# A change to a kernel

A Trainium2 kernel in Tile for eight cores. Each change is traced through the code before it is run; then its result is given, and at the end why.

## The inputs

From the reference program:

~~~python
kernel_name = 'mk_seq_preln_d1_jaxref_r8_66da82'
_drawn_inputs = setup_float32
def setup_float32(seed: int=0):
    np.random.seed(seed)
    _w = jnp.asarray
    def _L0_attn_setup():
        import jax, jax.numpy as jnp
        import numpy as np
        key = jax.random.key(0)
        ks = jax.random.split(key, 6)
        Bsz, S, H, N = (4, 512, 128, 32)
        return {'x': jax.random.normal(ks[0], (Bsz, S, H), jnp.float32), 'A': jax.random.normal(ks[1], (N, N), jnp.float32) * 0.01, 'Bm': jax.random.normal(ks[2], (N, N), jnp.float32) * 0.01, 'C': jax.random.normal(ks[3], (H, N), jnp.float32) * 0.01, 'D': jnp.full((H,), 0.01, jnp.float32), 'W_in': jax.random.normal(ks[4], (N, H), jnp.float32) / np.sqrt(H).astype(np.float32), 'b_in': jnp.zeros((N,), jnp.float32)}
    _L0_attn_in = _L0_attn_setup()
    def _L0_ffn_setup():
        import jax, jax.numpy as jnp
        import numpy as np
        D_MODEL = 128
        NUM_EXPERTS = 8
        HIDDEN = 512
        TOP_K = 2
        key = jax.random.key(0)
        ks = jax.random.split(key, 6)
        x = jax.random.normal(ks[0], (2, 128, D_MODEL), dtype=jnp.float32)
        gate_w = jax.random.normal(ks[1], (NUM_EXPERTS, D_MODEL), dtype=jnp.float32) * (1.0 / np.sqrt(D_MODEL))
        w1 = jax.random.normal(ks[2], (NUM_EXPERTS, HIDDEN, D_MODEL), dtype=jnp.float32) * (1.0 / np.sqrt(D_MODEL))
        b1 = jax.random.normal(ks[3], (NUM_EXPERTS, HIDDEN), dtype=jnp.float32) * 0.01
        w2 = jax.random.normal(ks[4], (NUM_EXPERTS, D_MODEL, HIDDEN), dtype=jnp.float32) * (1.0 / np.sqrt(HIDDEN))
        b2 = jax.random.normal(ks[5], (NUM_EXPERTS, D_MODEL), dtype=jnp.float32) * 0.01
        return {'x': x, 'gate_w': gate_w, 'w1': w1, 'b1': b1, 'w2': w2, 'b2': b2}
    _L0_ffn_in = _L0_ffn_setup()
    _d = {'L0_attn_x': _L0_attn_in['x'], 'L0_attn_A': _L0_attn_in['A'], 'L0_attn_Bm': _L0_attn_in['Bm'], 'L0_attn_C': _L0_attn_in['C'], 'L0_attn_D': _L0_attn_in['D'], 'L0_attn_W_in': _L0_attn_in['W_in'], 'L0_attn_b_in': _L0_attn_in['b_in'], 'L0_ffn_gate_w': _L0_ffn_in['gate_w'], 'L0_ffn_w1': _L0_ffn_in['w1'], 'L0_ffn_b1': _L0_ffn_in['b1'], 'L0_ffn_w2': _L0_ffn_in['w2'], 'L0_ffn_b2': _L0_ffn_in['b2']}
    _x0 = _d['L0_attn_x']
    _d['L0_attn_x'] = jax.random.normal(jax.random.fold_in(jax.random.key(0), 1), (16, 256, 128), dtype=_x0.dtype)
    del _x0
    return _d
def setup_float32(seed=0):
    import zlib
    import numpy as np
    out = dict(_drawn_inputs(seed))
    spreads = {'L0_attn_D': (0.009999999776482582, 0.6), 'L0_attn_b_in': (0.0, 0.8)}
    factors = {'L0_attn_A': 8.0,
     'L0_attn_Bm': 3.528,
     'L0_attn_C': 3.329,
     'L0_attn_W_in': 3.179,
     'L0_ffn_b1': 8.0,
     'L0_ffn_b2': 8.0}
    for name, (base, spread) in spreads.items():
        noise = np.random.default_rng([zlib.crc32(name.encode()), seed]).standard_normal(out[name].shape)
        drawn = base * np.exp(spread * noise) if base else spread * noise
        out[name] = jnp.asarray(drawn.astype(out[name].dtype))
    for name, factor in factors.items():
        out[name] = (out[name] * factor).astype(out[name].dtype)
    return out
def setup_inputs():
    return {k: jnp.asarray(v).astype(jnp.bfloat16) for k, v in setup_float32(0).items()}
~~~

## The kernel

This version passes the check below.

~~~python
import math
import concourse.bass as bass
from concourse import mybir
from concourse.masks import make_identity
from concourse.libnrt import (
    PhysicalAddress,
    get_dma_mask_from_physical,
    logical_to_physical_core_id,
)
CORES = ("core_a", "core_b", "hbm")
BF = mybir.dt.bfloat16
F32 = mybir.dt.float32
ACTF = mybir.ActivationFunctionType
ALU = mybir.AluOpType
POOL = mybir.EngineType.Pool
ORDERED = {mybir.EngineType.PE, mybir.EngineType.Activation, mybir.EngineType.DVE, mybir.EngineType.Pool}
EPS = 1e-5
def input_shard_spec():
    return {"L0_attn_x": (CORES, None, None)}
def kernel(tc, ins, outs):
    nc = tc.nc
    V, S, T, G = nc.vector, nc.scalar, nc.tensor, nc.gpsimd
    x_in = ins["L0_attn_x"]
    out = outs[0]
    x_view = x_in.rearrange("s (c j) d -> (s c) j d", j=4)
    out_view = out.rearrange("(r s) (c j) d -> (s c) r j d", s=2, j=4)
    groups = [list(range(8))]
    with (
        tc.tile_pool(name="const", bufs=1) as cp,
        tc.tile_pool(name="work", bufs=1) as wp,
        tc.tile_pool(name="hs", bufs=3) as hp,
        tc.tile_pool(name="ps", bufs=1, space=bass.MemoryType.PSUM) as pp,
    ):
        x = cp.tile([128, 4, 128], BF, name="x")
        XR = cp.tile([128, 512], BF, name="XR")
        W1T = cp.tile([128, 8, 512], BF, name="W1T")
        W2T = cp.tile([128, 4, 8, 128], BF, name="W2T")
        PA = cp.tile([32, 32], BF, name="PA")
        wi = cp.tile([32, 128], BF, name="wi")
        wic = cp.tile([128, 128], BF, name="wic")
        bm = cp.tile([32, 32], BF, name="bm")
        bi = cp.tile([32, 1], BF, name="bi")
        bip = cp.tile([128, 1], BF, name="bip")
        rmb = cp.tile([128, 1], BF, name="rmb")
        cn = cp.tile([128, 128], BF, name="cn")
        gn = cp.tile([128, 128], BF, name="gn")
        b1n = cp.tile([32, 128], BF, name="b1n")
        b2d = cp.tile([128, 4, 128], BF, name="b2d")
        nc.sync.dma_start(out=PA[:], in_=ins["L0_attn_A"][:, :])
        nc.scalar.dma_start(out=x[:], in_=x_view)
        nc.sync.dma_start(out=wi[:], in_=ins["L0_attn_W_in"][:, :])
        nc.sync.dma_start_transpose(out=XR[:], in_=x_in.rearrange("s t d -> (s t) d"))
        nc.sync.dma_start(out=bi[:], in_=ins["L0_attn_b_in"][:].unsqueeze(1))
        w1v = ins["L0_ffn_w1"].rearrange("e h d -> (e h) d")
        w2v = ins["L0_ffn_w2"].rearrange("e d h -> (e d) h")
        for a, b in ((0, 2), (2, 5), (5, 8)):
            nc.sync.dma_start_transpose(
                out=W1T[:, a:b, :].rearrange("d e h -> d (e h)"), in_=w1v[512 * a : 512 * b, :]
            )
            nc.sync.dma_start_transpose(
                out=W2T[:, :, a:b, :].rearrange("p c e d -> p c (e d)"), in_=w2v[128 * a : 128 * b, :]
            )
        def ps_s(shape, dt=F32, name="s"):
            return pp.tile(shape, dt, name=name, tag="s", bufs=2)
        def ps_h(shape, dt=F32, name="hh"):
            return pp.tile(shape, dt, name=name, tag="h", bufs=4)
        warm = cp.tile([128, 1], F32, name="warm")
        epst = cp.tile([128, 1], F32, name="epst")
        euler = cp.tile([128, 4], F32, name="euler")
        def powers(n, name):
            return cp.tile([128, n, 32], BF, name=name)
        TW = powers(8, "TW")
        TR = powers(5, "TR")
        TS = powers(6, "TS")
        TQ = powers(8, "TQ")
        TV = powers(4, "TV")
        PB = powers(8, "PB")
        PX = powers(5, "PX")
        PR = powers(5, "PR")
        T8 = powers(4, "T8")
        ones = cp.tile([128, 128], BF, name="ones")
        sel = cp.tile([128, 128], BF, name="sel")
        cen = cp.tile([128, 128], BF, name="cen")
        gc = cp.tile([128, 2, 8], BF, name="gc")
        ident = cp.tile([128, 128], BF, name="ident")
        pieces = (slice(0, 2), slice(2, 4))
        parts = [(0, (1, 8)), (1, (1, 3)), (1, (3, 7)), (1, (7, 8))]
        recv = [cp.tile([128, r1 - r0, 2, 128], BF, name="recv%d" % i) for i, (_, (r0, r1)) in enumerate(parts)]
        bmT = cp.tile([128, 32], BF, name="bmT")
        bmT4 = cp.tile([128, 4, 32], BF, name="bmT4")
        gT = cp.tile([128, 8], BF, name="gT")
        CT = cp.tile([128, 136], BF, name="CT")
        BD = cp.tile([128, 4, 136], BF, name="BD")
        b1T = cp.tile([128, 8, 4], F32, name="b1T")
        bB = cp.tile([128, 1], F32, name="bB")
        U = cp.tile([128, 4, 32], BF, name="U")
        UT = cp.tile([128, 2, 64], BF, name="UT")
        QP = cp.tile([128, 4, 4, 32], BF, name="QP")
        QD = cp.tile([128, 7, 32], BF, name="QD")
        E = cp.tile([128, 2, 64], BF, name="E")
        cwb = cp.tile([128, 128], BF, name="cwb")
        XRv = XR[:].rearrange("d (sc j) -> d j sc", j=4)
        P1 = PA[:]
        order = tc.manual_schedule(engines=ORDERED)
        order.__enter__()
        G.dma_start(out=bm[:], in_=ins["L0_attn_Bm"][:, :])
        make_identity(nc, ident[:])
        V.memset(warm[:], 1.0)
        V.memset(ones[:], 1.0)
        for t in (TW, PX, PB, T8, TR, bmT, wic, rmb, epst, cn, gn, sel):
            V.memset(t[:], EPS if t is epst else 0.0)
        V.memset(sel[32:33, :], 1.0)
        G.memset(bip[:], 0.0)
        for dst in (TW[0:32, 4, :], PB[0:32, 0, :]):
            G.tensor_copy(out=dst, in_=ident[0:32, 0:32])
        G.dma_start(out=cn[:, 0:32], in_=ins["L0_attn_C"][:, :])
        G.dma_start(out=cn[:, 32:33], in_=ins["L0_attn_D"][:].unsqueeze(1))
        S.activation(out=warm[:], in_=warm[:], func=ACTF.Sqrt)
        S.dma_start(out=gn[0:8, :], in_=ins["L0_ffn_gate_w"][:, :])
        def fill(n, w=4, alloc=ps_h):
            p = alloc([128, 128 * w], name="fill")
            for _ in range(n):
                T.matmul(
                    p[:].rearrange("a (w b) -> a w b", w=w), ones[:],
                    ones[:].unsqueeze(1).to_broadcast([128, w, 128]), start=True, stop=True,
                )
        def step(parts):
            ps = []
            for dst, lhsT, rhs, n, eng in parts:
                p = ps_h([lhsT.shape[-1], n, 32], name="pw")
                T.matmul(p[:], lhsT, rhs, start=True, stop=True)
                ps.append(p)
            def evict(i):
                dst, _, _, _, eng = parts[i]
                if eng is S:
                    S.copy(out=dst, in_=ps[i][0:32])
                else:
                    V.tensor_copy(out=dst, in_=ps[i][0:32])
            return evict
        st1 = wp.tile([128, 4, 6], F32, name="st1")
        mv1 = wp.tile([128, 4, 2], F32, name="mv1")
        rs1 = wp.tile([128, 4], F32, name="rs1")
        wjunk = wp.tile([32, 128], F32, name="wjunk")
        rmean = wp.tile([32, 1], F32, name="rmean")
        Vp = wp.tile([128, 32], BF, name="Vp")
        yl = [pp.tile([128, 2, 136], F32, name="yl", tag="y", bufs=2) for _ in range(2)]
        def four(t, i):
            return t[:, i : i + 4, :].rearrange("m j n -> m (j n)")
        def warmup(n):
            for _ in range(n):
                T.matmul(yl[1][:, 0, 0:128], ones[:], ones[:], start=True, stop=True)
        V.transpose(out=TW[0:32, 3, :], in_=P1)
        for t in (TS, TQ, TV, PR):
            V.memset(t[:], 0.0)
        T_ = TW[0:32]
        warmup(17)
        ev = step([(PX[0:32, 0:1], T_[:, 3, :], PA[:].unsqueeze(1), 1, S), (T_[:, 2:3], P1, T_[:, 3:4], 1, V)])
        warmup(3)
        ev(0)
        ev(1)
        ev = step([
            (PB[0:32, 1:2], four(TW, 2), PX[:, 0:1], 1, S), (TW[0:32, 0:2], four(PX, 0), TW[:, 2:4], 2, S),
        ])
        T.matmul(yl[0][:, :, 0:128], ident[:], x[:, 0:2, :], start=True, stop=False)
        warmup(2)
        V.bn_stats(out=st1[:, 0, :], in_=x[:, 0, :])
        ev(0)
        ev(1)
        S.activation(out=wjunk[:], in_=wi[:], func=ACTF.Copy, scale=-1.0 / 128.0, accum_out=rmean[:])
        V.transpose(out=bmT[0:32, :], in_=bm[:])
        V.tensor_copy(out=wic[0:32, :], in_=wi[:])
        V.bn_stats(out=st1[:, 1, :], in_=x[:, 1, :])
        G.tensor_copy(out=TR[0:32, 0, :], in_=TW[0:32, 3, :])
        G.tensor_scalar(out=cen[:], in0=ident[:], scalar1=-1.0 / 128.0, scalar2=None, op0=ALU.add)
        G.tensor_copy(out=TS[0:32, 0, :], in_=TW[0:32, 3, :])
        ev = step([
            (PB[0:32, 2:3], four(TW, 0), PB[:, 1:2], 1, S), (T8[0:32, 0:1], four(PB, 1), TW[:, 0:1], 1, S),
        ])
        vps = ps_s([128, 32])
        T.matmul(vps[:], wic[:], bmT[:], start=True, stop=False)
        warmup(3)
        V.bn_stats(out=st1[:, 2, :], in_=x[:, 2, :])
        V.tensor_copy(out=rmb[0:32, :], in_=rmean[:])
        ev(0)
        ev(1)
        V.bn_stats(out=st1[:, 3, :], in_=x[:, 3, :])
        for j in range(4):
            V.bn_aggr(out=mv1[:, j, :], in_=st1[:, j, :])
        ev = step([
            (PB[0:32, 3:5], four(T8, 0), PB[:, 1:3], 2, V), (TR[0:32, 1:2], four(PB, 2), T8[:, 0:1], 1, S),
        ])
        T.matmul(vps[:], rmb[:].to_broadcast([128, 128]), bmT[:], start=False, stop=True)
        gps = ps_h([128, 8])
        T.matmul(gps[:], gn[:], ident[:, 0:8], start=True, stop=True)
        ev(1)
        ev(0)
        S.activation(out=rs1[:], in_=mv1[:, :, 1], func=ACTF.Sqrt, bias=epst[:], scale=1.0)
        V.tensor_copy(out=Vp[:], in_=vps[:])
        S.copy(out=gT[:], in_=gps[:])
        warmup(2)
        T.matmul(yl[1][:, :, 0:128], ident[:], x[:, 2:4, :], start=True, stop=False)
        ev = step([
            (PX[0:32, 1:2], four(TR, 1), PB[:, 4:5], 1, S), (TS[0:32, 1:3], four(PB, 4), TR[:, 0:2], 2, V),
        ])
        wps = ps_s([128, 4, 32])
        for j in range(4):
            T.matmul(wps[:, j, :], XRv[:, j, :], Vp[:], start=True, stop=True)
        gcb = ps_h([128, 8])
        T.matmul(gcb[:], cen[:], gT[:], start=True, stop=True)
        qps = ps_h([128, 4, 32])
        T.matmul(qps[:], TW[:, 1:5, :].rearrange("m j n -> m (j n)"), PB[:, 0:4, :], start=True, stop=True)
        ev(0)
        V.reciprocal(out=rs1[:], in_=rs1[:])
        ev(1)
        V.tensor_tensor(out=U[:], in0=wps[:], in1=rs1[:].unsqueeze(2).to_broadcast([128, 4, 32]), op=ALU.mult)
        G.tensor_copy(out=bmT4[:], in_=bmT[:].unsqueeze(1).to_broadcast([128, 4, 32]))
        G.tensor_copy(out=TQ[0:32, 0, :], in_=TW[0:32, 3, :])
        G.tensor_copy(out=PR[0:32, 0, :], in_=ident[0:32, 0:32])
        G.memset(E[:], 0.0)
        G.memset(QD[:, 4:7], 0.0)
        G.tensor_copy(out=bip[0:32, :], in_=bi[:])
        G.tensor_copy(out=TQ[0:32, 1, :], in_=TS[0:32, 1, :])
        G.memset(b2d[:], 0.0)
        G.memset(cwb[:], 0.0)
        G.memset(euler[:], math.e)
        p6 = [ps_h([128, 3, 32]), ps_h([128, 40])]
        T.matmul(p6[0][:], four(PX, 1), TS[:, 0:3], start=True, stop=True)
        T.matmul(p6[1][:, 0:32], four(TS, 2), PX[:, 1, :], start=True, stop=True)
        bbp = ps_s([128, 1])
        T.matmul(bbp[:], bmT4[:].rearrange("p j n -> p (j n)"), bip[:], start=True, stop=True)
        cps = ps_h([128, 128], BF)
        T.transpose(out=cps[:], in_=cn[:], identity=ident[:])
        tps = ps_s([128, 128], BF)
        T.transpose(out=tps[:], in_=U[:].rearrange("p j n -> p (j n)"), identity=ident[:])
        def qp_ev(i):
            S.copy(
                out=QP[:, 2 * i : 2 * i + 2], in_=qps[:, 2 * i : 2 * i + 2, :].unsqueeze(2).to_broadcast([128, 2, 4, 32])
            )
        qp_ev(0)
        V.tensor_copy(out=gc[:, 0, :], in_=gcb[:])
        V.tensor_copy(out=bB[:], in_=bbp[:])
        V.tensor_copy(out=TQ[0:32, 2:5, :], in_=p6[0][0:32])
        V.tensor_tensor(out=gc[:, 1, :], in0=gcb[:], in1=gc[:, 0, :], op=ALU.subtract)
        S.copy(out=PR[0:32, 1, :], in_=p6[1][0:32, 0:32])
        qp_ev(1)
        S.copy(out=CT[:, 0:128], in_=cps[:])
        V.tensor_scalar(
            out=UT[:].rearrange("k s c -> k (s c)"), in0=tps[:], scalar1=bB[:], scalar2=None, op0=ALU.add
        )
        p7 = ps_h([128, 5, 32])
        T.matmul(p7[:, 4, :], four(TQ, 4), PR[:, 1, :], start=True, stop=True)
        T.matmul(p7[:, 0:4, :], four(PR, 1), TQ[:, 0:4, :], start=True, stop=True)
        S.copy(out=PR[0:32, 2, :], in_=p7[0:32, 4, :])
        S.copy(out=TV[0:32], in_=p7[0:32, 0:4, :])
        cgp = ps_s([128, 8])
        for i in range(2):
            T.matmul(cgp[:], cn[:], gc[:, i, :], start=i == 0, stop=i == 1)
        S.copy(out=CT[:, 128:136], in_=cgp[:])
        sp1 = [ps_s([128, 64]), ps_h([128, 64])]
        for sq in range(2):
            for k in range(4):
                T.matmul(
                    sp1[sq][:, k:64], QP[:, k].rearrange("p q n -> p (q n)"), UT[:, sq, 0 : 64 - k],
                    start=k == 0, stop=k == 3,
                )
        G.dma_start(out=b1n[:], in_=ins["L0_ffn_b1"].rearrange("e (hc p) -> (e hc) p", p=128))
        for j in range(4):
            G.dma_start(out=b2d[8 * j : 8 * j + 8, j, :], in_=ins["L0_ffn_b2"][:, :])
        for q in range(4):
            for sq, eng in ((0, V.tensor_copy), (1, S.copy)):
                eng(out=E[32 * q : 32 * q + 32, sq, 4 * q : 64], in_=sp1[sq][32 * q : 32 * q + 32, 0 : 64 - 4 * q])
        dps = ps_h([128, 4, 32])
        T.matmul(dps[:, 0:3, :], four(TQ, 0), PR[:, 0:3], start=True, stop=True)
        T.matmul(dps[:, 3, :], four(TV, 0), PR[:, 2, :], start=True, stop=True)
        V.tensor_copy(out=QD[:, 0:4], in_=dps[:])
        gps_ = []
        for q in range(2):
            gp = ps_h([128, 2, 136])
            for jj in range(2):
                j = 2 * q + jj
                T.matmul(
                    gp[:, jj, :], four(TW, 4 - j), CT[:],
                    start=True, stop=True,
                )
            gps_.append(gp)
        S.copy(out=BD[:, 0:2, :], in_=gps_[0][:])
        V.tensor_copy(out=BD[:, 2:4, :], in_=gps_[1][:])
        sp2 = ps_s([128, 2, 64])
        for m in range(4):
            T.matmul(
                sp2[:, :, 16 * m + 1 : 64], four(QD, m), E[:, :, 0 : 63 - 16 * m], start=m == 0, stop=m == 3
            )
        V.tensor_tensor(out=UT[0:32, :, 1:64], in0=sp2[0:32, :, 1:64], in1=UT[0:32, :, 1:64], op=ALU.add)
        for h in range(2):
            for jj in range(2):
                for i in range(2):
                    T.matmul(yl[h][:, jj, 128:136], XRv[:, 2 * h + jj, :], gc[:, i, :], start=False, stop=False)
            T.matmul(
                yl[h][:], sel[:], CT[:].unsqueeze(1).to_broadcast([128, 2, 136]), start=False, stop=False,
            )
            T.matmul(
                yl[h][:], UT[:].rearrange("k s c -> k (s c)"), BD[:, 2 * h : 2 * h + 2, :],
                start=False, stop=True,
            )
        b1p = ps_h([128, 32], BF)
        T.transpose(out=b1p[:], in_=b1n[:], identity=ident[0:32, 0:32])
        fill(14, 1)
        st2 = wp.tile([128, 4, 6], F32, name="st2")
        mv2 = wp.tile([128, 4, 2], F32, name="mv2")
        rs2 = wp.tile([128, 4], F32, name="rs2")
        xn = [wp.tile([128, 128], BF, name="xn%d" % j) for j in range(4)]
        XN = wp.tile([128, 4, 128], BF, name="XN")
        def stats(h):
            for jj in range(2):
                V.bn_stats(out=st2[:, 2 * h + jj, :], in_=yl[h][:, jj, 0:128])
        def aggr(j0, j1):
            for j in range(j0, j1):
                V.bn_aggr(out=mv2[:, j, :], in_=st2[:, j, :])
        def root(h):
            hs_ = slice(2 * h, 2 * h + 2)
            S.activation(out=rs2[:, hs_], in_=mv2[:, hs_, 1], func=ACTF.Sqrt, bias=epst[:], scale=1.0)
        def recip(h):
            hs_ = slice(2 * h, 2 * h + 2)
            V.reciprocal(out=rs2[:, hs_], in_=rs2[:, hs_])
        def norm(j):
            V.tensor_scalar(
                out=xn[j][:], in0=yl[j // 2][:, j % 2, 0:128], scalar1=mv2[:, j, 0:1],
                scalar2=rs2[:, j : j + 1], op0=ALU.subtract, op1=ALU.mult,
            )
        nb2 = wp.tile([128, 4], F32, name="nb2")
        def shift(j):
            V.scalar_tensor_tensor(
                out=nb2[:, j : j + 1], in0=mv2[:, j, 0:1], scalar=-1.0, in1=rs2[:, j : j + 1],
                op0=ALU.mult, op1=ALU.mult,
            )
        def norm_act(j):
            S.activation(
                out=xn[j][:], in_=acc[:, j, :], func=ACTF.Identity, bias=nb2[:, j : j + 1], scale=rs2[:, j : j + 1]
            )
        def turn(h):
            tp2 = ps_s([128, 2, 128], BF)
            for jj in range(2):
                T.transpose(out=tp2[:, jj, :], in_=xn[2 * h + jj][:], identity=ident[:])
            return tp2
        def put(h, tp2):
            V.tensor_copy(out=XN[:, 2 * h : 2 * h + 2, :], in_=tp2[:])
        acl = wp.tile([128, 4, 136], F32, name="acl")
        acc, logit = acl[:, :, 0:128], acl[:, :, 128:136]
        stats(0)
        aggr(0, 1)
        aggr(1, 2)
        root(0)
        S.copy(out=acl[:, 0:2, :], in_=yl[0][:])
        stats(1)
        S.copy(out=acl[:, 2:4, :], in_=yl[1][:])
        recip(0)
        aggr(2, 4)
        root(1)
        shift(1)
        norm(0)
        norm_act(1)
        recip(1)
        shift(3)
        norm(2)
        norm_act(3)
        S.copy(out=b1T[:].rearrange("p e c -> p (e c)"), in_=b1p[:])
        tp = turn(0)
        fill(4, 1)
        put(0, tp)
        m8 = wp.tile([128, 4, 8], F32, name="m8")
        is1 = wp.tile([128, 4, 8], F32, name="is1")
        is2 = wp.tile([128, 4, 8], F32, name="is2")
        dl = wp.tile([128, 4], F32, name="dl")
        p1 = wp.tile([128, 4], F32, name="p1")
        p2 = wp.tile([128, 4], F32, name="p2")
        cw = wp.tile([128, 4, 8], F32, name="cw")
        def wide(v):
            return v.unsqueeze(2).to_broadcast([128, 4, 8])
        def gate_a():
            for j in range(4):
                V.max(out=m8[:, j, :], in_=logit[:, j, :])
            V.tensor_tensor(out=dl[:], in0=m8[:, :, 1], in1=m8[:, :, 0], op=ALU.subtract)
        def gate_b():
            V.tensor_tensor(out=dl[:], in0=dl[:], in1=rs2[:], op=ALU.mult)
            G.tensor_tensor(out=p2[:], in0=euler[:], in1=dl[:], op=ALU.pow)
        def gate_m(k, dst):
            V.tensor_tensor(
                out=dst[:], in0=logit, in1=m8[:, :, k : k + 1].to_broadcast([128, 4, 8]), op=ALU.is_ge
            )
        def gate_c():
            V.tensor_scalar(out=p1[:], in0=p2[:], scalar1=1.0, scalar2=None, op0=ALU.add)
            gate_m(0, is1)
        def gate_d():
            V.reciprocal(out=p1[:], in_=p1[:])
            gate_m(1, is2)
        def gate_e():
            V.tensor_tensor(out=p2[:], in0=p2[:], in1=p1[:], op=ALU.mult)
            V.tensor_tensor(out=is1[:], in0=is1[:], in1=wide(p1[:]), op=ALU.mult)
            V.tensor_tensor(out=is2[:], in0=is2[:], in1=wide(p2[:]), op=ALU.mult)
            V.tensor_tensor(out=cw[:], in0=is1[:], in1=is2[:], op=ALU.max)
            G.tensor_copy(out=cwb[:, 0:32], in_=cw[:].rearrange("p j e -> p (j e)"))
        cT = wp.tile([128, 128], BF, name="cT")
        def b2_a():
            ctp = pp.tile([128, 128], BF, name="ctp", tag="y", bufs=2)
            T.transpose(out=ctp[:], in_=cwb[:], identity=ident[:])
            V.tensor_copy(out=cT[:], in_=ctp[:])
        def b2_b():
            b2p = pp.tile([128, 4, 128], F32, name="b2p", tag="y", bufs=2)
            T.matmul(b2p[:], cT[:], b2d[:], start=True, stop=True)
            V.tensor_tensor(out=acc, in0=b2p[:], in1=acc, op=ALU.add)
        ob = [cp.tile([128, p.stop - p.start, 128], BF, name="ob%d" % i) for i, p in enumerate(pieces)]
        place = {j: (i, j - p.start) for i, p in enumerate(pieces) for j in range(p.start, p.stop)}
        def ps_y(shape, dt=F32, name="yy"):
            return pp.tile(shape, dt, name=name, tag="y", bufs=2)
        def up_mm(e, js, banks=None, after={}):
            n = len(js)
            hs = hp.tile([128, 4, 128 * n], BF, name="hs", tag="hs%d" % n, bufs=4 if n == 2 else 3)
            h = []
            for hc, bank in enumerate(banks or (ps_h, ps_h, ps_h, ps_y)):
                h.append(bank([128, 128 * n], name="h"))
                T.matmul(
                    h[hc][:], W1T[:, e, 128 * hc : 128 * hc + 128], XN[:, js[0] : js[-1] + 1, :], start=True, stop=True,
                )
                if hc in after:
                    after[hc]()
            return hs, h
        def up_ev(e, hs, h, hc, eng):
            bias = b1T[:, e, hc : hc + 1]
            if eng is S:
                S.activation(out=hs[:, hc, :], in_=h[hc][:], func=ACTF.Relu, bias=bias)
            else:
                V.tensor_scalar(out=hs[:, hc, :], in0=h[hc][:], scalar1=bias, scalar2=0.0, op0=ALU.add, op1=ALU.max)
        def up(e, js, dve=3, banks=None):
            hs, h = up_mm(e, js, banks)
            for hc in range(4):
                up_ev(e, hs, h, hc, V if hc == dve else S)
            return hs
        def down_mm(e, js, hs, base=0, bank=ps_s):
            o = bank([128, len(js), 128], name="o")
            for jj, j in enumerate(js):
                for hc in range(4):
                    T.matmul(
                        o[:, jj, :], hs[:, hc, 128 * (j - base) : 128 * (j - base) + 128], W2T[:, hc, e, :],
                        start=hc == 0, stop=hc == 3,
                    )
            return o
        def down_ev(e, js, o):
            for jj, j in enumerate(js):
                i, k = place[j]
                V.scalar_tensor_tensor(
                    out=ob[i][:, k, :] if e == 7 else acc[:, j, :], in0=o[:, jj, :],
                    scalar=cw[:, j, e : e + 1], in1=acc[:, j, :], op0=ALU.mult, op1=ALU.add,
                )
        def down_last(e, js, hs, base):
            o = [ps_h([128, 1, 128], name="ol") for _ in js]
            for hc in (0, 1, 3, 2):
                for jj, j in enumerate(js):
                    T.matmul(
                        o[jj][:, 0, :], hs[:, hc, 128 * (j - base) : 128 * (j - base) + 128], W2T[:, hc, e, :],
                        start=hc == 0, stop=hc == 2,
                    )
            for jj, j in enumerate(js):
                down_ev(e, [j], o[jj])
        def down(e, js, hs, base=0):
            down_ev(e, js, down_mm(e, js, hs, base))
        lo, hi, al = [0, 1], [2, 3], [0, 1, 2, 3]
        gate_a()
        h0l, t0l = up_mm(0, lo, [ps_h] * 4, {0: lambda: put(1, turn(1))})
        gate_b()
        h0h, t0h = up_mm(0, hi, [ps_y, ps_y, ps_s, ps_s])
        for hc in range(3):
            up_ev(0, h0l, t0l, hc, S)
        up_ev(0, h0l, t0l, 3, V)
        up_ev(0, h0h, t0h, 0, S)
        up_ev(0, h0h, t0h, 1, V)
        up_ev(0, h0h, t0h, 2, S)
        up_ev(0, h0h, t0h, 3, V)
        h1, t1 = up_mm(1, al, [ps_h] * 4)
        for hc in (0, 1, 3):
            up_ev(1, h1, t1, hc, S)
        gate_c()
        gate_d()
        gate_e()
        up_ev(1, h1, t1, 2, V)
        def first():
            o = [down_mm(0, lo, h0l), down_mm(0, hi, h0h, 2)]
            down_ev(0, lo, o[0])
            down_ev(0, hi, o[1])
        h2, t2 = up_mm(2, al, [ps_y, ps_h, ps_h, ps_h], {0: first})
        for hc in range(4):
            up_ev(2, h2, t2, hc, V if hc == 3 else S)
        down_ev(1, al, down_mm(1, al, h1, bank=ps_y))
        b2_a()
        h3 = up(3, al, banks=[ps_h, ps_h, ps_h, ps_s])
        down(2, al, h2)
        b2_b()
        pid = nc.sync.partition_id()
        with tc.collective(replica_groups=groups, shared_outs=[r[:] for r in recv], sems=4) as cc:
            def send(hf):
                js = pieces[hf]
                for arm in tc.SwitchCoreId([POOL]):
                    rank = arm.logical % 8
                    base = arm.logical - rank
                    phys = [
                        logical_to_physical_core_id(base + r, arm.node_id_4, trn_type="TRN2")
                        for r in range(8)
                    ]
                    for i, (piece, (r0, r1)) in enumerate(parts):
                        if piece != hf:
                            continue
                        if rank == 0:
                            cc.wait_entry_barrier(synchronizes=[recv[i][:]])
                            inc = sum(
                                get_dma_mask_from_physical(phys[r], phys[0]).bit_count() for r in range(r0, r1)
                            )
                            cc.wait_inc(cc.sems[i], inc, acquire=[recv[i][:]])
                        elif r0 <= rank < r1:
                            pa = PhysicalAddress.from_phys(phys[0], node_id=arm.node_id_4)
                            cc.remote_dma(
                                recv[i][:, rank - r0], ob[hf][:], remote_sem=cc.sems[i],
                                pid=pa.pnc, routing_id=pa.rid,
                                dma_engine_mask=get_dma_mask_from_physical(phys[rank], phys[0]),
                            )
                with tc.If(pid == 0):
                    nc.sync.dma_start(out=out_view[:, 0, js, :], in_=ob[hf][:])
                    for i, (piece, (r0, r1)) in enumerate(parts):
                        if piece == hf:
                            nc.sync.dma_start(out=out_view[:, r0:r1, js, :], in_=recv[i][:])
            prev = (3, al, h3)
            for e in (4,):
                hs = up(e, al)
                down(*prev)
                prev = (e, al, hs)
            h5l = up(5, lo)
            down(*prev)
            h6l = up(6, lo)
            down(5, lo, h5l)
            h7l = up(7, lo)
            down(6, lo, h6l)
            h5h = up(5, hi)
            down(7, lo, h7l)
            order.__exit__(None, None, None)
            send(0)
            order = tc.manual_schedule(engines=ORDERED)
            order.__enter__()
            h6h = up(6, hi)
            down(5, hi, h5h, 2)
            h7h = up(7, hi)
            down(6, hi, h6h, 2)
            down_last(7, hi, h7h, 2)
            order.__exit__(None, None, None)
            send(1)
~~~

## The check

Each version is built for the chip and then run in the instruction-level simulator with its race detector on. The run must end, and the outputs must be finite and agree with the reference within bounds. A version can fail by a data race, a semaphore race, a deadlock, NaN or inf, wrong values, a read of memory that it has not written, or a refusal by the build. The simulator fills memory that was never written with NaN and refuses most reads of bytes that still belong to an earlier tile. Tile gives a tile its slot at its first write; tiles of one tag take their slots in the order in which the code first writes them, while other ready work may be reordered; a deadlock over slots is found when the kernel is built.

## Change 1, to the kernel above

~~~diff
--- before.py
+++ after.py
@@ -153,7 +153,7 @@
         for t in (TS, TQ, TV, PR):
             V.memset(t[:], 0.0)
         T_ = TW[0:32]
-        warmup(17)
+        warmup(15)
         ev = step([(PX[0:32, 0:1], T_[:, 3, :], PA[:].unsqueeze(1), 1, S), (T_[:, 2:3], P1, T_[:, 3:4], 1, V)])
         warmup(3)
         ev(0)
@@ -199,6 +199,8 @@
         S.copy(out=gT[:], in_=gps[:])
         warmup(2)
         T.matmul(yl[1][:, :, 0:128], ident[:], x[:, 2:4, :], start=True, stop=False)
+        G.tensor_copy(out=bmT4[:], in_=bmT[:].unsqueeze(1).to_broadcast([128, 4, 32]))
+        G.tensor_copy(out=bip[0:32, :], in_=bi[:])
         ev = step([
             (PX[0:32, 1:2], four(TR, 1), PB[:, 4:5], 1, S), (TS[0:32, 1:3], four(PB, 4), TR[:, 0:2], 2, V),
         ])
@@ -207,18 +209,18 @@
             T.matmul(wps[:, j, :], XRv[:, j, :], Vp[:], start=True, stop=True)
         gcb = ps_h([128, 8])
         T.matmul(gcb[:], cen[:], gT[:], start=True, stop=True)
+        bbp = ps_s([128, 1])
+        T.matmul(bbp[:], bmT4[:].rearrange("p j n -> p (j n)"), bip[:], start=True, stop=True)
         qps = ps_h([128, 4, 32])
         T.matmul(qps[:], TW[:, 1:5, :].rearrange("m j n -> m (j n)"), PB[:, 0:4, :], start=True, stop=True)
         ev(0)
         V.reciprocal(out=rs1[:], in_=rs1[:])
         ev(1)
         V.tensor_tensor(out=U[:], in0=wps[:], in1=rs1[:].unsqueeze(2).to_broadcast([128, 4, 32]), op=ALU.mult)
-        G.tensor_copy(out=bmT4[:], in_=bmT[:].unsqueeze(1).to_broadcast([128, 4, 32]))
         G.tensor_copy(out=TQ[0:32, 0, :], in_=TW[0:32, 3, :])
         G.tensor_copy(out=PR[0:32, 0, :], in_=ident[0:32, 0:32])
         G.memset(E[:], 0.0)
         G.memset(QD[:, 4:7], 0.0)
-        G.tensor_copy(out=bip[0:32, :], in_=bi[:])
         G.tensor_copy(out=TQ[0:32, 1, :], in_=TS[0:32, 1, :])
         G.memset(b2d[:], 0.0)
         G.memset(cwb[:], 0.0)
@@ -226,10 +228,6 @@
         p6 = [ps_h([128, 3, 32]), ps_h([128, 40])]
         T.matmul(p6[0][:], four(PX, 1), TS[:, 0:3], start=True, stop=True)
         T.matmul(p6[1][:, 0:32], four(TS, 2), PX[:, 1, :], start=True, stop=True)
-        bbp = ps_s([128, 1])
-        T.matmul(bbp[:], bmT4[:].rearrange("p j n -> p (j n)"), bip[:], start=True, stop=True)
-        cps = ps_h([128, 128], BF)
-        T.transpose(out=cps[:], in_=cn[:], identity=ident[:])
         tps = ps_s([128, 128], BF)
         T.transpose(out=tps[:], in_=U[:].rearrange("p j n -> p (j n)"), identity=ident[:])
         def qp_ev(i):
@@ -237,13 +235,12 @@
                 out=QP[:, 2 * i : 2 * i + 2], in_=qps[:, 2 * i : 2 * i + 2, :].unsqueeze(2).to_broadcast([128, 2, 4, 32])
             )
         qp_ev(0)
+        V.tensor_copy(out=bB[:], in_=bbp[:])
         V.tensor_copy(out=gc[:, 0, :], in_=gcb[:])
-        V.tensor_copy(out=bB[:], in_=bbp[:])
+        V.tensor_tensor(out=gc[:, 1, :], in0=gcb[:], in1=gc[:, 0, :], op=ALU.subtract)
         V.tensor_copy(out=TQ[0:32, 2:5, :], in_=p6[0][0:32])
-        V.tensor_tensor(out=gc[:, 1, :], in0=gcb[:], in1=gc[:, 0, :], op=ALU.subtract)
         S.copy(out=PR[0:32, 1, :], in_=p6[1][0:32, 0:32])
         qp_ev(1)
-        S.copy(out=CT[:, 0:128], in_=cps[:])
         V.tensor_scalar(
             out=UT[:].rearrange("k s c -> k (s c)"), in0=tps[:], scalar1=bB[:], scalar2=None, op0=ALU.add
         )
@@ -252,9 +249,12 @@
         T.matmul(p7[:, 0:4, :], four(PR, 1), TQ[:, 0:4, :], start=True, stop=True)
         S.copy(out=PR[0:32, 2, :], in_=p7[0:32, 4, :])
         S.copy(out=TV[0:32], in_=p7[0:32, 0:4, :])
+        cps = ps_h([128, 128], BF)
+        T.transpose(out=cps[:], in_=cn[:], identity=ident[:])
         cgp = ps_s([128, 8])
         for i in range(2):
             T.matmul(cgp[:], cn[:], gc[:, i, :], start=i == 0, stop=i == 1)
+        S.copy(out=CT[:, 0:128], in_=cps[:])
         S.copy(out=CT[:, 128:136], in_=cgp[:])
         sp1 = [ps_s([128, 64]), ps_h([128, 64])]
         for sq in range(2):
@@ -284,7 +284,7 @@
                 )
             gps_.append(gp)
         S.copy(out=BD[:, 0:2, :], in_=gps_[0][:])
-        V.tensor_copy(out=BD[:, 2:4, :], in_=gps_[1][:])
+        S.copy(out=BD[:, 2:4, :], in_=gps_[1][:])
         sp2 = ps_s([128, 2, 64])
         for m in range(4):
             T.matmul(
~~~

### Trace

1. Hunks in order.
 - `warmup(17)` becomes `warmup(15)`: matmuls into `yl[1]`, tag "y".
 - The Pool copies into `bmT4` and `bip[0:32]` move up, ahead of the `PX`/`TS` step.
 - `bbp` (tag "s") and its matmul move up, between `gcb` and `qps`.
 - `cps` (tag "h") and its transpose leave the place before `tps`.
 - DVE order becomes `bB`, `gc[:,0]`, `gc[:,1]`, `TQ[2:5]`; it was `gc0`, `bB`, `TQ`, `gc1`.
 - `S.copy(out=CT[:, 0:128]...)` moves down. `cps` reappears after `p7` and before `cgp`, with the CT copy after `cgp`.
 - The second `BD` evacuation goes from V to S.

2. Does `warmup(15)` change any data? All its matmuls write `yl[1][:, 0, 0:128]` with `start=True`. The later `T.matmul(yl[1][:, :, 0:128], ident[:], x[:, 2:4, :], start=True, stop=False)` overwrites those columns. The first write of `yl[1]` still comes before that of `yl[0]`. Only the repeat count differs.

3. Who writes the inputs of the moved Pool copies? `bmT` is zeroed whole by the V memset loop, then `V.transpose(out=bmT[0:32, :], in_=bm[:])` fills 32 rows; both stand above the new copy. `bip` is zeroed by `G.memset(bip[:], 0.0)` at the start, and `bi` comes from a sync DMA issued before the weight transposes. So `bmT4` and `bip` are complete before `bbp`, and Tile derives the waits from these accesses. Both are SBUF, legal for Pool.

4. Can the earlier Pool copies block a cycle? Ahead of them on Pool sit the `TR`, `cen` and `TS` copies. They then wait for V's transpose and for the `bi` DMA; neither waits on these copies. Up to the `bi` load the sync queue holds no wait on Pool work. A late `bi` delays `TQ[0]` and `PR[0]` but nothing that `bi` needs.

5. Tag "s", two slots: `vps`, `wps`, `bbp`, `tps`, `cgp`, `sp1[0]`, `sp2`, the same sequence as before. `bbp` needs `vps` gone: `V.tensor_copy(out=Vp[:], in_=vps[:])` precedes and `wps` already consumed `Vp`. `tps` needs `wps` gone: it reads `U`, whose V instruction reads `wps`. `cgp` needs `bbp` gone, released by the `bB` copy, which waits only on the `bbp` matmul. `sp1[0]` needs `tps` gone: the `UT` add releases it, and `sp1` reads `UT`. `sp2` can take `cgp`'s slot after the second CT copy.

6. Tag "h", four slots: step pair, `gcb`, `qps`, `p6[0]`, `p6[1]`, `p7`, `cps`, `sp1[1]`, `dps`, two `gp`. `p6[0]` and `p6[1]` follow the pair's `ev(0)` and `ev(1)`. Can `p7` hang with `gcb`, `qps`, `p6[0]`, `p6[1]` live? V runs `bB`, `gc0`, `gc1`, `TQ`; the first three need only `bbp` and `gcb`, and `TQ` needs `p6[0]`. S runs `qp_ev(0)`, `PR[1]`, `qp_ev(1)`. None needs `p7`. All four old tiles therefore drain, giving slots to `p7`, `cps`, `sp1[1]` and `dps`.

7. The two `gp` tiles need `p7` and `cps` drained. S order is `PR[2]`, `TV`, CT from `cps`, CT from `cgp`, then the `E` copies and `BD`. The CT copies need `cps` and `cgp`, both earlier on PE, and `cgp` needs `gc`, done on V before `UT`. No copy waits on a `gp` it must free.

8. Is CT read before its later write? First readers are the `gp` matmuls `four(TW, 4 - j), CT[:]`, then the `sel` matmuls; both stand after both CT copies. `cn` is zeroed, then loaded by two DMAs long before. `cps` is BF like `cn`, so the transpose dtype agrees.

9. Reordered `gc`: `gc[:,1]` reads `gcb` and `gc[:,0]`, written immediately before it on V. The Trainium skill's vector page warns that the pipeline drain does not make such a read safe without a semaphore; the dependency is an ordinary tracked tile access, so Tile supplies the wait. `bB` still precedes the `UT` add using it as scalar.

10. `S.copy(out=BD[:, 2:4, :], in_=gps_[1][:])`: F32 PSUM [128,2,136], 1088 bytes in one bank, to BF SBUF, legal for ScalarE. On S it follows `BD[:, 0:2]`; PE writes both `gp` tiles without waiting between. V loses one job and goes on to the `UT` add after `sp2`, which needs `QD` and `E` only. `fill(14, 1)` and `b1p` wait on slots that `gp` copies and `QD` release.

11. PSUM banks: 2 "s", 4 "h", 2 "y" still make 8, and each live tile owns its bank, so `bbp` beside `wps` and `cps` beside `p7` do not share one. `bbp` is one closed group with `start=True`.

12. Weighing: arithmetic is the same and no slot cycle appears. The riskiest access is `p7` and then `cps` taking "h" slots; the V and S evacuations of `gcb`, `qps` and `p6`, all free of `p7`, close it. The forecast is a pass.

Verdict before the run: it passes the check (chance of passing: 95 in 100).

### Result

The version passed the check.

## Why change 1 passed

A near version read memory that it had not written, or went out of bounds:

~~~text
concourse.bass_interp.WorkerFailure: Worker process crashed during simulation: 1 (exit code 1), 2 (exit code 1), 3 (exit code 1), 4 (exit code 1), 5 (exit code 1), 6 (exit code 1), 7 (exit code 1), 8 (exit code 1)
Worker 1 raised RuntimeError: Attempt to read data for sbuf tensor bmT4_154 (id: 43) accessed memory that's uninitialized
(The other workers' errors are in this exception's `raised`, and on stderr.)
~~~

From that version to this one:

~~~diff
--- before.py
+++ after.py
@@ -200,4 +200,6 @@
         warmup(2)
         T.matmul(yl[1][:, :, 0:128], ident[:], x[:, 2:4, :], start=True, stop=False)
+        G.tensor_copy(out=bmT4[:], in_=bmT[:].unsqueeze(1).to_broadcast([128, 4, 32]))
+        G.tensor_copy(out=bip[0:32, :], in_=bi[:])
         ev = step([
             (PX[0:32, 1:2], four(TR, 1), PB[:, 4:5], 1, S), (TS[0:32, 1:3], four(PB, 4), TR[:, 0:2], 2, V),
@@ -216,10 +218,8 @@
         ev(1)
         V.tensor_tensor(out=U[:], in0=wps[:], in1=rs1[:].unsqueeze(2).to_broadcast([128, 4, 32]), op=ALU.mult)
-        G.tensor_copy(out=bmT4[:], in_=bmT[:].unsqueeze(1).to_broadcast([128, 4, 32]))
         G.tensor_copy(out=TQ[0:32, 0, :], in_=TW[0:32, 3, :])
         G.tensor_copy(out=PR[0:32, 0, :], in_=ident[0:32, 0:32])
         G.memset(E[:], 0.0)
         G.memset(QD[:, 4:7], 0.0)
-        G.tensor_copy(out=bip[0:32, :], in_=bi[:])
         G.tensor_copy(out=TQ[0:32, 1, :], in_=TS[0:32, 1, :])
         G.memset(b2d[:], 0.0)
~~~

The most breakable place is the hoisted `T.matmul(bbp[:], bmT4[:].rearrange("p j n -> p (j n)"), bip[:], start=True, stop=True)`. It now stands between `gcb` and `qps`, so its operands must be written above that point. The line that keeps it right is `G.tensor_copy(out=bmT4[:], in_=bmT[:].unsqueeze(1).to_broadcast([128, 4, 32]))`, moved ahead of the `step` call. `bmT` itself was already filled by the V memset and `V.transpose(out=bmT[0:32, :], in_=bm[:])`.

In the near version both Pool copies still stood after the `U` multiply, below the matmul. Tile orders a read behind writes traced before it. The later copy was therefore no producer for that read, and the simulator reported `bmT4` as uninitialized. The message names only the tensor; the matmul is the reader, since no other instruction of the kernel reads `bmT4`.

`bip` would have failed more quietly there: `G.memset(bip[:], 0.0)` had already written it, so the matmul would have read zeros instead of `bi` (not run). Moving `G.tensor_copy(out=bip[0:32, :], in_=bi[:])` up closes that too. The deciding rule, that a producer must be written before its reader, comes from the code's order and the message.

On a chip. No chip run of this version is shown, and a pass in the simulator leaves that open.

The trace in hindsight. The forecast was right. Step 3 decided it: it found both moved Pool copies, and their own sources, ahead of `bbp`. Step 12 ranked `p7` and `cps` as the riskiest, while the near run points to `bmT4`, a place step 3 had already closed.

Step 10 is false where it says "`fill(14, 1)` and `b1p` wait on slots that `gp` copies and `QD` release". In the four-slot "h" tag the four tiles before `b1p` are `sp1[1]`, `dps` and two `gp`. `b1p` and `fill` can follow `sp1[1]`, released by the `E` copies, and `dps`, released by the `QD` copy. No cycle results.

The pass settles the slot doubts of steps 5 to 7 for the build and simulator.

To carry over. When a matmul is hoisted in a Tile kernel, check that every copy filling its operands is also above its new place. Check separately an operand that was zeroed early, since a missing later copy there leaves readable zeros rather than unwritten memory.
